# Move the V bias into the output bias, the V copy to ScalarE, and one rotary add in four from GpSimd to VectorE

A Trainium2 kernel in raw Bass, reviewed for correctness before it was run.

## The reference

~~~python
import numpy as np
import jax
import jax.numpy as jnp
def _softmax(x, axis=-1):
    return jax.nn.softmax(x, axis=axis)
def _gelu(x):
    return jax.nn.gelu(x, approximate=True)
def _silu(x):
    return jax.nn.silu(x)
def _sigmoid(x):
    return jax.nn.sigmoid(x)
def _layernorm(x, axis=-1, eps=1e-05):
    m = jnp.mean(x, axis=axis, keepdims=True)
    v = jnp.var(x, axis=axis, keepdims=True)
    return (x - m) / jnp.sqrt(v + eps)
def _scatter_add(tgt, idx, src, axis=0):
    return tgt.at[idx].add(src)
def _segment_sum(src, seg, n):
    return jax.ops.segment_sum(src, seg, n)
kernel_name = 'mk_prb_d1_jaxref_r4_e74d09'
def setup_inputs(seed: int=0):
    np.random.seed(seed)
    _w = jnp.asarray
    def _L0_attn_setup():
        import jax, jax.numpy as jnp
        import numpy as np
        B, N, D, H = (4, 512, 256, 16)
        Dh = D // H
        ROPE_THETA = 10000.0
        def _rope(x):
            n, d = (x.shape[-2], x.shape[-1])
            inv_freq = 1.0 / ROPE_THETA ** (jnp.arange(0, d, 2, dtype=jnp.float32) / d)
            freqs = jnp.arange(n, dtype=jnp.float32)[:, None] * inv_freq[None, :]
            freqs = jnp.repeat(freqs, 2, axis=-1)
            cos, sin = (jnp.cos(freqs), jnp.sin(freqs))
            x1 = x[..., ::2]
            x2 = x[..., 1::2]
            rot = jnp.stack([-x2, x1], axis=-1).reshape(x.shape)
            return x * cos + rot * sin
        key = jax.random.key(seed)
        ks = jax.random.split(key, 9)
        s = 0.02
        return {'x': jax.random.normal(ks[0], (B, N, D), dtype=jnp.float32), 'Wq': jax.random.normal(ks[1], (D, D), dtype=jnp.float32) * s, 'bq': jax.random.normal(ks[2], (D,), dtype=jnp.float32) * s, 'Wk': jax.random.normal(ks[3], (D, D), dtype=jnp.float32) * s, 'bk': jax.random.normal(ks[4], (D,), dtype=jnp.float32) * s, 'Wv': jax.random.normal(ks[5], (D, D), dtype=jnp.float32) * s, 'bv': jax.random.normal(ks[6], (D,), dtype=jnp.float32) * s, 'Wo': jax.random.normal(ks[7], (D, D), dtype=jnp.float32) * s, 'bo': jax.random.normal(ks[8], (D,), dtype=jnp.float32) * s}
    _L0_attn_in = _L0_attn_setup()
    def _L0_ffn_setup():
        import jax, jax.numpy as jnp
        import numpy as np
        import math
        D_IN = 256
        FEATURES = (1024, 1024, 256)
        BATCH, SEQ = (8, 512)
        def _conn_dense(kernel_bool, x):
            w = jnp.where(kernel_bool, jnp.float32(1.0), jnp.float32(-1.0))
            return x @ w
        key = jax.random.key(seed)
        kx, kk0, kk1, kk2 = jax.random.split(key, 4)
        x = jax.random.normal(kx, (BATCH, SEQ, D_IN), dtype=jnp.float32)
        k0 = jax.random.randint(kk0, (2 * D_IN, FEATURES[0]), 0, 2).astype(jnp.bool_)
        k1 = jax.random.randint(kk1, (FEATURES[0], FEATURES[1]), 0, 2).astype(jnp.bool_)
        k2 = jax.random.randint(kk2, (FEATURES[1], FEATURES[2]), 0, 2).astype(jnp.bool_)
        s0 = jnp.asarray(1.0 / math.sqrt(2 * D_IN), dtype=jnp.float32)
        s1 = jnp.asarray(1.0 / math.sqrt(FEATURES[0]), dtype=jnp.float32)
        s2 = jnp.asarray(1.0 / math.sqrt(FEATURES[1]), dtype=jnp.float32)
        return {'x': x, 'k0': k0, 'k1': k1, 'k2': k2, 's0': s0, 's1': s1, 's2': s2}
    _L0_ffn_in = _L0_ffn_setup()
    _d = {'L0_attn_x': _L0_attn_in['x'], 'L0_attn_Wq': _L0_attn_in['Wq'], 'L0_attn_bq': _L0_attn_in['bq'], 'L0_attn_Wk': _L0_attn_in['Wk'], 'L0_attn_bk': _L0_attn_in['bk'], 'L0_attn_Wv': _L0_attn_in['Wv'], 'L0_attn_bv': _L0_attn_in['bv'], 'L0_attn_Wo': _L0_attn_in['Wo'], 'L0_attn_bo': _L0_attn_in['bo'], 'L0_ffn_k0': _L0_ffn_in['k0'], 'L0_ffn_k1': _L0_ffn_in['k1'], 'L0_ffn_k2': _L0_ffn_in['k2'], 'L0_ffn_s0': _L0_ffn_in['s0'], 'L0_ffn_s1': _L0_ffn_in['s1'], 'L0_ffn_s2': _L0_ffn_in['s2']}
    _x0 = _d['L0_attn_x']
    _d['L0_attn_x'] = jax.random.normal(jax.random.fold_in(jax.random.key(seed), 1), (4, 2048, 256), dtype=_x0.dtype)
    del _x0
    return _d
def reference(L0_attn_x, L0_attn_Wq, L0_attn_bq, L0_attn_Wk, L0_attn_bk, L0_attn_Wv, L0_attn_bv, L0_attn_Wo, L0_attn_bo, L0_ffn_k0, L0_ffn_k1, L0_ffn_k2, L0_ffn_s0, L0_ffn_s1, L0_ffn_s2):
    def _L0_attn_ref(x, Wq, bq, Wk, bk, Wv, bv, Wo, bo):
        import jax, jax.numpy as jnp
        import numpy as np
        B, N, D, H = (4, 512, 256, 16)
        Dh = D // H
        ROPE_THETA = 10000.0
        def _rope(x):
            n, d = (x.shape[-2], x.shape[-1])
            inv_freq = 1.0 / ROPE_THETA ** (jnp.arange(0, d, 2, dtype=jnp.float32) / d)
            freqs = jnp.arange(n, dtype=jnp.float32)[:, None] * inv_freq[None, :]
            freqs = jnp.repeat(freqs, 2, axis=-1)
            cos, sin = (jnp.cos(freqs), jnp.sin(freqs))
            x1 = x[..., ::2]
            x2 = x[..., 1::2]
            rot = jnp.stack([-x2, x1], axis=-1).reshape(x.shape)
            return x * cos + rot * sin
        b, n, d = x.shape
        split = lambda t: t.reshape(b, n, H, Dh).transpose(0, 2, 1, 3)
        q = split(x @ Wq + bq)
        k = split(x @ Wk + bk)
        v = split(x @ Wv + bv)
        q = _rope(q)
        k = _rope(k)
        scores = jnp.einsum('bhnd,bhmd->bhnm', q, k) / jnp.sqrt(jnp.float32(d))
        weights = jax.nn.softmax(scores, axis=-1)
        inter = jnp.einsum('bhnm,bhmd->bhnd', weights, v)
        inter = inter.transpose(0, 2, 1, 3).reshape(b, n, d)
        return inter @ Wo + bo
    def _L0_ffn_ref(x, k0, k1, k2, s0, s1, s2):
        import jax, jax.numpy as jnp
        import numpy as np
        import math
        D_IN = 256
        FEATURES = (1024, 1024, 256)
        BATCH, SEQ = (8, 512)
        def _conn_dense(kernel_bool, x):
            w = jnp.where(kernel_bool, jnp.float32(1.0), jnp.float32(-1.0))
            return x @ w
        h = jnp.concatenate([x, -x], axis=-1)
        h = s0 * _conn_dense(k0, h)
        h = jax.nn.relu(h) * 2
        h = s1 * _conn_dense(k1, h)
        h = jax.nn.relu(h) * 2
        h = s2 * _conn_dense(k2, h)
        return h
    x = L0_attn_x
    xn = _layernorm(x, axis=-1)
    x = x + _L0_attn_ref(xn, L0_attn_Wq, L0_attn_bq, L0_attn_Wk, L0_attn_bk, L0_attn_Wv, L0_attn_bv, L0_attn_Wo, L0_attn_bo) + _L0_ffn_ref(xn, L0_ffn_k0, L0_ffn_k1, L0_ffn_k2, L0_ffn_s0, L0_ffn_s1, L0_ffn_s2)
    return x
_drawn_inputs = setup_inputs
def setup_inputs(seed=0):
    import zlib
    import numpy as np
    out = dict(_drawn_inputs(seed))
    spreads = {}
    factors = {'L0_attn_Wq': 8.0,
     'L0_attn_bq': 8.0,
     'L0_attn_Wk': 8.0,
     'L0_attn_bk': 8.0,
     'L0_attn_Wv': 8.0,
     'L0_attn_bv': 8.0,
     'L0_attn_Wo': 8.0,
     'L0_attn_bo': 6.527}
    for name, (base, spread) in spreads.items():
        noise = np.random.default_rng([zlib.crc32(name.encode()), seed]).standard_normal(out[name].shape)
        drawn = base * np.exp(spread * noise) if base else spread * noise
        out[name] = jnp.asarray(drawn.astype(out[name].dtype))
    for name, factor in factors.items():
        out[name] = (out[name] * factor).astype(out[name].dtype)
    return out
~~~

## The kernel before

This version passed the check below.

Parts that the change does not touch are left out, as marked.

~~~python
from contextlib import ExitStack
import numpy as np
import concourse.bass as bass
from concourse import mybir
ALU = mybir.AluOpType
ACT = mybir.ActivationFunctionType
AX = mybir.AxisListType
F32 = mybir.dt.float32
F32R = mybir.dt.float32r
BF16 = mybir.dt.bfloat16
U8 = mybir.dt.uint8
I32 = mybir.dt.int32
P = 128
B, N, D, H = 4, 2048, 256, 16
DH = D // H
T = B * N
G = B * H
F = 1024
C = 512
NC = T // C
CB = N // C
TT = C // P
DT = D // P
FT = F // P
KT = N // P
PARTS = 3
AUG = 6 * DH
ROWS = AUG + PARTS
EPS = 1e-5
SCALE = 1.0 / float(np.sqrt(np.float32(D)))
SAFE = 40.0
THETA = 10000.0
HEADS = 4
PASSES = G // HEADS
STEPS = HEADS * KT
PBUF = 4
BANKS = 3
FFN_FROM = 2
PIECES = 4
ACT_TURN = 25
SPLIT_AT = 44
SUMS = 2 * FT
GROUPS = SUMS + TT
# ... lines 44 to 62 left out
TURNS, ENDS, ORDER = zip(*(turns(p) for p in (False, True)))
# ... lines 64 to 69 left out
def prepare(nc, a, w, scratch):
    ctx = ExitStack()
    with ctx:
        def sb(name, shape, dt):
            return ctx.enter_context(nc.sbuf_tensor(name, shape, dt))
        def sem(name):
            return ctx.enter_context(nc.semaphore(name))
# ... lines 77 to 87 left out
        xnT = sb("xnT", [P, 2, DT, C], F32)
        cos = sb("cos", [P, N], F32)
        sin = sb("sin", [P, N], F32)
        wqk = sb("wqk", [P, 2, DT, D], F32)
        wv = sb("wv", [P, DT, D], F32)
        bqk = sb("bqk", [P, 2, DT], F32)
        bv = sb("bv", [P, D], F32)
        ident = sb("ident", [P, P], F32)
        per_head_f = sb("per_head_f", [P, 32], F32)
        per_head = sb("per_head", [P, 32], BF16)
        qk = sb("qk", [P, 4, C], F32)
        swapped = sb("swapped", [P, 2, C], F32)
        by_cos = sb("by_cos", [P, 2, C], F32)
        turned = sb("turned", [P, 2, C], F32)
        rest = sb("rest", [P, 2, C], F32)
# ... lines 103 to 125 left out
        ps_t = ctx.enter_context(nc.psum_tensor("ps_t", [P, DT, C], F32))
        ps_p = ctx.enter_context(nc.psum_tensor("ps_p", [P, 2, C], F32))
        ps_v = ctx.enter_context(nc.psum_tensor("ps_v", [P, TT, D], F32))
        ps_n = ctx.enter_context(nc.psum_tensor("ps_n", [P, 2, C], F32))
# ... lines 130 to 142 left out
        signs_ready = sem("signs_ready")
        d0_ready = sem("d0_ready")
        xn_ready = sem("xn_ready")
        xn_used = sem("xn_used")
        xnT_ready = sem("xnT_ready")
        xnT_stored = [sem(f"xnT_stored{u}") for u in range(2)]
        proj_ready = sem("proj_ready")
        qk_ready = sem("qk_ready")
        square_ready = sem("square_ready")
        v_done = sem("v_done")
        norm_done = sem("norm_done")
        v_ready = sem("v_ready")
        v_stored = [sem(f"v_stored{u}") for u in range(2)]
        swap_begun = sem("swap_begun")
        swap_done = sem("swap_done")
        turn_step = sem("turn_step")
        turn_done = sem("turn_done")
        split_step = sem("split_step")
        parts_ready = sem("parts_ready")
        parts_stored = [sem(f"parts_stored{u}") for u in range(2)]
        norm_used = sem("norm_used")
# ... lines 164 to 178 left out
        def _(sp):
            sp.dma_start(ident[:], a["ident"]).then_inc(ident_loaded, 16)
            for n, name in enumerate(("Wq", "Wk")):
                sp.dma_start(wqk[:, n], a[name].rearrange("(k p) n -> p k n", p=P)).then_inc(weights_loaded, 16)
            for n, name in enumerate(("bq", "bk")):
                sp.dma_start(bqk[:, n], a[name].rearrange("(m p) -> p m", p=P), allow_slow_non_contiguous=True).then_inc(weights_loaded, 16)
            sp.dma_start(per_head_f[:], a["per_head"]).then_inc(weights_loaded, 16)
            sp.dma_start(wv[:], a["Wv"].rearrange("(k p) n -> p k n", p=P)).then_inc(weights_loaded, 16)
            sp.dma_start(bv[:], a["bv"].rearrange("(o n) -> o n", o=1).broadcast_to([P, D])).then_inc(weights_loaded, 16)
            sp.dma_start(cos[:], a["cos"]).then_inc(tables_loaded, 16)
            sp.dma_start(sin[:], a["sin"]).then_inc(tables_loaded, 16)
            for n, name in enumerate(("s0", "s1", "s2")):
                sp.dma_start(s_in[:, n:n + 1], a[name].broadcast_to([P, 1])).then_inc(ffn_loaded, 16)
            sp.dma_start(k0[:], a["k0"].rearrange("(k p) n -> p k n", p=P)).then_inc(ffn_loaded, 16)
            sp.dma_start(k1[:], a["k1"].rearrange("(k p) n -> p k n", p=P)).then_inc(ffn_loaded, 16)
            sp.dma_start(k2[:], a["k2"].rearrange("(k p) n -> p k n", p=P)).then_inc(ffn_loaded, 16)
            sp.wait_ge(consts_ready, 1)
            sp.dma_start(scratch["shift"][1:PARTS].rearrange("a g n -> (a g) n"), zero[:]).then_inc(fill_stored, 16)
            sp.sem_inc(xnT_stored[0], 16)
            sp.sem_inc(xnT_stored[1], 16)
            for u in range(2):
                sp.sem_inc(v_stored[u], 16)
                sp.sem_inc(parts_stored[u], 16)
            with sp.Fori(0, B) as b:
                for r in range(CB):
                    u = r % 2
                    sp.wait_ge(xnT_ready, 4 * b + (r + 1))
                    sp.dma_start(xnT_out[4 * b + r], xnT[:, u]).then_inc(xnT_stored[u], 16)
                    for j in range(4):
                        sp.wait_ge(parts_ready, 16 * b + (4 * r + j + 3))
                        sp.dma_start((q_out if j < DT else k_out)[b, j % DT, r], parts[:, j % 2]).then_inc(parts_stored[j % 2], 16)
                    sp.dma_start(v_out[b, r], v_sb[:, u].rearrange("p h t d -> p h (t d)")).then_inc(v_stored[u], 16)
            sp.wait_ge(fill_ready, 2)
            sp.dma_start(scratch["shift"][0], fill[:]).then_inc(fill_stored, 16)
            sp.wait_ge(fill_stored, 32)
            for u in range(2):
                sp.wait_ge(xnT_stored[u], 16 * (NC // 2 + 1))
                sp.wait_ge(v_stored[u], 16 * (NC // 2 + 1))
                sp.wait_ge(parts_stored[u], 16 * (2 * NC + 1))
        @block.scalar
        def _(act):
            for u in range(2):
                act.dma_start(x_chunk[:, u], x_c[0, u]).then_inc(chunk_loaded[u], 16)
            def deviation(n, u):
                act.wait_ge(var_ready, n + 1)
                nc.scalar.activation(std[:, u], var[:, u], ACT.Sqrt, bias=eps[:, 0:1], scale=1.0 / D).then_inc(std_ready, 1)
            def normalise(b, r):
                u = r % 2
                act.wait_ge(ln_ready, 4 * b + (r + 1))
                act.wait_ge(xn_used, 4 * b + (r + 1))
                for t in range(TT):
                    last = nc.scalar.activation(xn[:, u, t], x_chunk[:, u, t], ACT.Identity,
                                                bias=shift_ln[:, u, t:t + 1], scale=rstd[:, u, t:t + 1])
                last.then_inc(xn_ready, 1)
            def load_x(b, r, then):
                u = r % 2
                act.wait_ge(xn_ready, 4 * b + (r + 1))
                act.dma_start(x_chunk[:, u], x_c[then[0], then[1]]).then_inc(chunk_loaded[u], 16)
            def transposed(b, r):
                u = r % 2
                act.wait_ge(xn_used, 4 * b + (r + 3))
                act.wait_ge(xnT_stored[u], 32 * b + 16 * (r // 2 + 1))
                nc.scalar.activation(xnT[:, u].rearrange("p k n -> p (k n)"), ps_t[:].rearrange("p k n -> p (k n)"),
                                     ACT.Copy).then_inc(xnT_ready, 1)
            act.sem_inc(xn_used, 2)
            act.sem_inc(square_ready, 2)
            deviation(0, 0)
            normalise(0, 0)
            load_x(0, 0, (0, 2))
            deviation(1, 1)
            transposed(0, 0)
            def batch(b, last_batch):
                for r in range(CB):
                    act.wait_ge(weights_loaded, 16 * 7)
                    for j in range(4):
                        if j == 2 and exists(last_batch, r, 1):
                            normalise(*ahead(b, r, 1))
                            if exists(last_batch, r, 3):
                                load_x(*ahead(b, r, 1), ahead(b, r, 3))
                        bias = bqk[:, j // DT, j % DT:j % DT + 1]
                        act.wait_ge(proj_ready, 16 * b + (4 * r + j + 1))
                        act.wait_ge(turn_done, 16 * b + (4 * r + j + 1))
                        nc.scalar.activation(qk[:, j], ps_p[:, j % 2], ACT.Identity, bias=bias).then_inc(qk_ready, 1)
                        if j == 0:
                            act.wait_ge(norm_done, 4 * b + (r + 1))
                        nc.scalar.activation(square[:, j], ps_p[:, j % 2], ACT.Square, bias=bias).then_inc(square_ready, 1)
                    if exists(last_batch, r, 1):
                        transposed(*ahead(b, r, 1))
                    if exists(last_batch, r, 2):
                        deviation(4 * b + (r + 2), r % 2)
                    if last_batch:
                        part = slice(r * FT // CB, (r + 1) * FT // CB)
                        if r < DT:
                            nc.scalar.activation(w["w0"][:, r], d0[:, r], ACT.Copy, scale=sign[:, 0:1])
                        nc.scalar.activation(w["w1"][:, part].rearrange("p k n -> p (k n)"), k1[:, part].rearrange("p k n -> p (k n)"),
                                             ACT.Identity, bias=sign_n[:, 1:2], scale=sign2[:, 1:2])
                        nc.scalar.activation(w["w2"][:, part].rearrange("p k n -> p (k n)"), k2[:, part].rearrange("p k n -> p (k n)"),
                                             ACT.Identity, bias=minus_one[:, 0:1], scale=2.0)
            with act.Fori(0, B - 1) as b:
                batch(b, False)
            act.wait_ge(d0_ready, 1)
            act.wait_ge(signs_ready, 1)
            act.wait_ge(ffn_loaded, 16 * 6)
            batch(B - 1, True)
            act.wait_ge(bound2_ready, 1)
            nc.scalar.activation(bound[:], bound2[:], ACT.Sqrt).then_inc(bound_ready, 1)
        @block.tensor
        def _(pe):
            def turn(b, r):
                u = r % 2
                pe.wait_ge(xn_ready, 4 * b + (r + 1))
                for t in range(TT):
                    for k in range(DT):
                        last = nc.tensor.transpose(ps_t[:, k, t * P:(t + 1) * P], xn[:, u, t, k * P:(k + 1) * P], ident[:])
                last.then_inc(xn_used, 1)
            def batch(b, last_batch):
                for r in range(CB):
                    u = r % 2
                    pe.wait_ge(weights_loaded, 16 * 7)
                    pe.wait_ge(xnT_ready, 4 * b + (r + 1))
                    for j in range(4):
                        pe.wait_ge(square_ready, 16 * b + (4 * r + j + 1))
                        for k in range(DT):
                            last = nc.tensor.matmul(ps_p[:, j % 2], wqk[:, j // DT, k, (j % DT) * P:(j % DT + 1) * P], xnT[:, u, k],
                                                    start=(k == 0), stop=(k == DT - 1))
                        last.then_inc(proj_ready, 1)
                    if exists(last_batch, r, 1):
                        turn(*ahead(b, r, 1))
                    pe.wait_ge(v_ready, 4 * b + (r + 1))
                    for t in range(TT):
                        for k in range(DT):
                            last = nc.tensor.matmul(ps_v[:, t], xnT[:, u, k, t * P:(t + 1) * P], wv[:, k],
                                                    start=(k == 0), stop=(k == DT - 1))
                    last.then_inc(v_done, 1)
                    pe.wait_ge(consts_ready, 1)
                    pe.wait_ge(square_ready, 16 * b + (4 * r + 6))
# ... lines 315 to 324 left out
            pe.wait_ge(worst_ready, 1)
            nc.tensor.transpose(ps_t[0:1, 0, 0:P], worst[:], ident[:]).then_inc(worst_turned, 1)
            pe.wait_ge(bound_ready, 1)
            nc.tensor.matmul(ps_t[0:G, 1, 0:1], ones[:], bound[:], start=True, stop=True).then_inc(bound_spread, 1)
        @block.gpsimd
        def _(pool):
            pool.wait_ge(tables_loaded, 32)
            pool.sem_inc(turn_done, 4)
            with pool.Fori(0, B) as b:
                for r in range(CB):
                    for j in range(4):
                        at = slice(r * C, (r + 1) * C)
                        n = 4 * r + j
                        pool.wait_ge(qk_ready, 16 * b + (n + 1))
                        nc.gpsimd.tensor_tensor(by_cos[:, j % 2], qk[:, j], cos[:, at], ALU.mult).then_inc(turn_step, 1)
                        pool.wait_ge(swap_done, 16 * b + (n + 1))
                        nc.gpsimd.tensor_tensor(swapped[:, j % 2], swapped[:, j % 2], sin[:, at], ALU.mult).then_inc(turn_step, 1)
                        pool.wait_ge(turn_step, 32 * b + (2 * n + 2))
                        pool.wait_ge(parts_ready, 16 * b + (n + 1))
                        nc.gpsimd.tensor_tensor(turned[:, j % 2], by_cos[:, j % 2], swapped[:, j % 2], ALU.add).then_inc(turn_done, 1)
        @block.vector
        def _(dve):
            steps = [0]
            def done(ins, on=None):
                steps[0] += 1
                ins.then_inc(bound_step, 1)
# ... lines 351 to 359 left out
            def sums(bb, rr):
# ... lines 361 to 368 left out
                nc.vector.tensor_tensor(diff[:, u], even, odd, ALU.subtract)
                nc.vector.tensor_tensor(var[:, u], stats[:, u, :, 2], stats[:, u, :, 5], ALU.add).then_inc(stat_step, 1)
                dve.wait_ge(stat_step, 2 * n + 1)
                nc.vector.scalar_tensor_tensor(out=diff[:, u], in0=diff[:, u], scalar=D / 4.0, in1=diff[:, u],
                                               op0=ALU.mult, op1=ALU.mult).then_inc(stat_step, 1)
                dve.wait_ge(stat_step, 2 * n + 2)
                nc.vector.tensor_tensor(var[:, u], var[:, u], diff[:, u], ALU.add).then_inc(var_ready, 1)
            def factors(bb, rr):
                u, n = rr % 2, 4 * bb + rr
                dve.wait_ge(std_ready, n + 1)
                nc.vector.reciprocal(rstd[:, u], std[:, u]).then_inc(rstd_done, 1)
                dve.wait_ge(rstd_done, n + 1)
                nc.vector.scalar_tensor_tensor(out=shift_ln[:, u], in0=mean2[:, u], scalar=-0.5, in1=rstd[:, u],
                                               op0=ALU.mult, op1=ALU.mult).then_inc(ln_ready, 1)
            sums(0, 0)
            factors(0, 0)
            dve.wait_ge(weights_loaded, 16 * 7)
            nc.vector.tensor_copy(per_head[:], per_head_f[:]).then_inc(consts_ready, 1)
            dve.wait_ge(ffn_loaded, 16 * 6)
            nc.vector.tensor_tensor(d0[:], k0[:, 0:DT], k0[:, DT:2 * DT], ALU.subtract).then_inc(d0_ready, 1)
            done(nc.vector.tensor_scalar(sign2[:], s_in[:], 0.0, 2.0, ALU.is_ge, ALU.mult))
            done(nc.vector.tensor_scalar(sign[:], sign2[:], -1.0, None, ALU.add))
            done(nc.vector.tensor_tensor(size[:], s_in[:], sign[:], ALU.mult))
            done(nc.vector.tensor_scalar(sign2[:], sign[:], 2.0, None, ALU.mult))
            done(nc.vector.tensor_scalar(scale01[:], size[:, 0:1], size[:, 1:2], 8.0, ALU.mult, ALU.mult))
            done(nc.vector.tensor_tensor(w["scale"][:], scale01[:], s_in[:, 2:3], ALU.mult))
            nc.vector.tensor_scalar(sign_n[:], sign[:], -1.0, None, ALU.mult).then_inc(signs_ready, 1)
            def swap(b, n):
                dve.wait_ge(qk_ready, 16 * b + (n + 1))
                dve.wait_ge(turn_done, 16 * b + (n + 3))
                dve.sem_inc(swap_begun, 1)
                nc.vector.stream_shuffle(swapped[:, n % 2], qk[:, n % 4], [i ^ 1 for i in range(32)]).then_inc(swap_done, 1)
            def keep_norms(b, r):
                dve.wait_ge(norm_done, 4 * b + (r + 2))
                dve.wait_ge(norm_used, 4 * b + (r + 2))
                nc.vector.tensor_tensor(norms[:], norms[:], ps_n[:, r % 2], ALU.max).then_inc(norm_used, 1)
            def split(b, n):
                x, p = turned[:, n % 2], parts[:, n % 2]
                dve.wait_ge(turn_done, 16 * b + (n + 5))
                dve.wait_ge(parts_stored[n % 2], 128 * b + 16 * (n // 2 + 1))
                nc.vector.tensor_copy(p[:, 0], x).then_inc(split_step, 1)
                dve.wait_ge(split_step, 48 * b + (3 * n + 1))
                nc.vector.tensor_tensor(rest[:, n % 2], x, p[:, 0], ALU.subtract).then_inc(split_step, 1)
                dve.wait_ge(split_step, 48 * b + (3 * n + 2))
                nc.vector.tensor_copy(p[:, 1], rest[:, n % 2]).then_inc(split_step, 1)
                dve.wait_ge(split_step, 48 * b + (3 * n + 3))
                nc.vector.tensor_tensor(p[:, 2], rest[:, n % 2], p[:, 1], ALU.subtract).then_inc(parts_ready, 1)
            def bound_scores():
                dve.wait_ge(worst_turned, 1)
                done(nc.vector.tensor_copy(worst_row[:], ps_t[0:1, 0, 0:P]))
                done(nc.vector.tensor_tensor(prod[:], worst_row[:, 0:P // 2], worst_row[:, P // 2:P], ALU.mult))
                nc.vector.tensor_reduce(bound2[:], prod[:], AX.X, ALU.max).then_inc(bound2_ready, 1)
                dve.wait_ge(bound2_ready, 1)
                nc.vector.tensor_scalar(w["loose"][:], bound2[:], (SAFE / SCALE) ** 2, 0.0, ALU.is_le, ALU.is_equal).then_inc(fill_ready, 1)
            def spread_bound():
                dve.wait_ge(bound_spread, 1)
                done(nc.vector.tensor_scalar(bcol[:], ps_t[0:G, 1, 0:1], -1.0, None, ALU.mult))
                nc.vector.tensor_scalar(fill[:], zero[0:G], bcol[:, 0:1], None, ALU.add).then_inc(fill_ready, 1)
            def batch(b, last_batch):
                for r in range(CB):
# ... lines 429 to 436 left out
                    if not another:
                        keep_norms(b, r)
                        dve.wait_ge(norm_used, NC + 2)
                        nc.vector.tensor_reduce(worst[:], norms[:], AX.X, ALU.max).then_inc(worst_ready, 1)
                        split(b, n + 2)
                        bound_scores()
                    else:
                        split(b, n + 2)
                    if exists(last_batch, r, 2):
                        factors(*ahead(b, r, 2))
                    dve.wait_ge(v_done, 4 * b + (r + 1))
                    dve.wait_ge(v_stored[u], 32 * b + 16 * (r // 2 + 1))
                    for t in range(TT):
                        last = nc.vector.tensor_tensor(v_sb[:, u, :, t], ps_v[:, t].rearrange("p (h d) -> p h d", d=DH),
                                                       bv[:].rearrange("p (h d) -> p h d", d=DH), ALU.add)
                    last.then_inc(v_ready, 1)
                    if another:
                        keep_norms(b, r)
                        swap(b, n + 4)
                    split(b, n + 3)
                    if another:
                        swap(b, n + 5)
                    else:
                        spread_bound()
            sums(0, 1)
            factors(0, 1)
            swap(0, 0)
            swap(0, 1)
            with dve.Fori(0, B - 1) as b:
                batch(b, False)
            batch(B - 1, True)
def maxima(nc, w, scratch):
    ctx = ExitStack()
    with ctx:
        def sb(name, shape, dt):
            return ctx.enter_context(nc.sbuf_tensor(name, shape, dt))
        def sem(name):
            return ctx.enter_context(nc.semaphore(name))
# ... lines 475 to 479 left out
        ps = ctx.enter_context(nc.psum_tensor("ps_max", [P, 2, N], F32))
# ... lines 481 to 489 left out
        def _(sp):
            loose = sp.value_load(w["loose"][0:1, 0:1], min_val=0, max_val=1)
            with sp.If(loose > 0):
                with sp.Fori(0, G) as g:
# ... lines 494 to 496 left out
                    for n in range(PARTS):
                        sp.dma_start(shift_out[g, n], parts[:, n], allow_slow_non_contiguous=True).then_inc(shift_stored, 16)
                sp.wait_ge(shift_stored, 16 * PARTS * (G + 1))
        @block.tensor
# ... lines 501 to 514 left out
        def _(dve):
            loose = dve.value_load(w["loose"][0:1, 0:1], min_val=0, max_val=1)
            with dve.If(loose > 0):
                dve.sem_inc(scores_used, 2)
                dve.sem_inc(shift_stored, 16 * PARTS)
                with dve.Fori(0, G) as g:
                    for t in range(KT):
                        dve.wait_ge(scores_ready, KT * g + (KT + t + 1))
                        nc.vector.tensor_reduce(least[:, t:t + 1], ps[:, t % 2], AX.X, ALU.max, negate=True).then_inc(scores_used, 1)
                    dve.wait_ge(scores_used, KT * g + (KT + 2))
                    dve.wait_ge(shift_stored, 16 * PARTS * g + 16 * PARTS)
                    nc.vector.tensor_copy(parts[:, 0], least[:]).then_inc(split_step, 1)
                    dve.wait_ge(split_step, 3 * g + 1)
                    nc.vector.tensor_tensor(rest[:], least[:], parts[:, 0], ALU.subtract).then_inc(split_step, 1)
                    dve.wait_ge(split_step, 3 * g + 2)
                    nc.vector.tensor_copy(parts[:, 1], rest[:]).then_inc(split_step, 1)
                    dve.wait_ge(split_step, 3 * g + 3)
                    nc.vector.tensor_tensor(parts[:, 2], rest[:], parts[:, 1], ALU.subtract).then_inc(shift_ready, 1)
K_LOADS = (0, 3), (0, 2), (0, 1)
Q_LOADS = (0, 3), (1, 2), (2, 1)
LOADS = len(K_LOADS) + len(Q_LOADS)
def load_rows(nc, sp, scratch, g, q_rows, k_rows, loaded):
    k_head, q_head = (scratch[name].rearrange("a (g d) n -> g a d n", d=DH) for name in ("k", "q"))
    row = 0
    for (k_from, count), (part, _) in zip(K_LOADS, Q_LOADS):
        to = slice(row, row + count * DH)
        sp.dma_start(k_rows[to, :], k_head[g, k_from:k_from + count]).then_inc(loaded, 16)
        sp.dma_start(q_rows[to, :], q_head[g, part:part + 1].broadcast_to([count, DH, N])).then_inc(loaded, 16)
        row += count * DH
def attend(nc, a, w, scratch, out):
    ctx = ExitStack()
    with ctx:
        def sb(name, shape, dt):
            return ctx.enter_context(nc.sbuf_tensor(name, shape, dt))
        def sem(name):
            return ctx.enter_context(nc.semaphore(name))
# ... lines 551 to 561 left out
        h1_lo = sb("h1_lo", [P, FT, C], F32R)
        h2_hi = sb("h2_hi", [P, FT, C], F32R)
        h2_lo = sb("h2_lo", [P, FT, C], F32R)
        rest = sb("rest_sum", [P, TT, D], F32)
        bo = sb("bo", [P, D], F32)
        wo = sb("wo", [P, DT, D], F32)
        headsT = sb("headsT", [P, DT, C], F32)
        y = sb("y", [P, TT, D], F32)
        last_headsT = probs[:, :, 0:DT * C].rearrange("p r (k n) -> p r k n", k=DT)
        last_y = probs[:, :, DT * C:DT * C + TT * D].rearrange("p r (t d) -> p r t d", t=TT)
        ps_s = ctx.enter_context(nc.psum_tensor("ps_s", [P, 2, 2, C], F32))
        ps_o = ctx.enter_context(nc.psum_tensor("ps_o", [P, C], F32))
        ps_f = ctx.enter_context(nc.psum_tensor("ps_f", [P, BANKS, C], F32))
        rows_loaded = [sem(f"rows_loaded{u}") for u in range(2)]
        v_loaded = [sem(f"v_loaded{u}") for u in range(2)]
        consts_loaded = sem("out_consts_loaded")
        xT_loaded = sem("xT_loaded")
        x_loaded = sem("x_loaded")
        y_loaded = sem("y_loaded")
        last_loaded = [sem(f"last_loaded{r}") for r in range(CB)]
        rows_set = sem("rows_set")
        turn_begun = sem("turn_begun")
        place_begun = sem("place_begun")
        v_placed = sem("v_placed")
        scores_ready = sem("scores_ready")
        probs_ready = sem("probs_ready")
        pv_done = sem("pv_done")
# ... lines 589 to 614 left out
        def _(sp):
# ... lines 616 to 620 left out
            def store_head(i, j):
                u = j % 2
                sp.wait_ge(heads_ready, HEADS * i + (j + 1))
                for c in range(CB):
                    sp.dma_start(out_rows[HEADS * i + j, :, c * C:(c + 1) * C], heads[32 * c:32 * c + DH, u]).then_inc(heads_stored[u], 16)
            def one_pass(b, r, last):
                i = CB * b + r
# ... lines 628 to 639 left out
                for j in range(HEADS):
# ... lines 641 to 651 left out
                    if j == 2 and projects:
                        sp.wait_ge(group_used, groups_before(i, True) + (ORDER[True][GROUPS + TT - 1] + 1 + BANKS))
                        sp.sem_inc(turn_begun, 1)
                        sp.dma_start(y_out[b - 1, r], y[:]).then_inc(y_stored, 16)
# ... lines 656 to 661 left out
            load_head(0, 0)
            load_v(0, 0)
            sp.dma_start(xT[:], xT_src[0, 0]).then_inc(xT_loaded, 16)
            load_head(1, 1)
            load_v(1, 1)
            sp.dma_start(bo[:], a["bo"].rearrange("(o n) -> o n", o=1).broadcast_to([P, D])).then_inc(consts_loaded, 16)
            sp.dma_start(wo[:], a["Wo"].rearrange("(k p) n -> p k n", p=P)).then_inc(consts_loaded, 16)
            sp.sem_inc(rest_stored, 16)
            sp.sem_inc(y_stored, 16)
            sp.sem_inc(heads_stored[0], 16 * CB)
            sp.sem_inc(heads_stored[1], 16 * CB)
            for r in range(CB):
                one_pass(0, r, False)
# ... lines 675 to 689 left out
        @block.scalar
        def _(act):
            def exponentials(i, s):
                for half in range(2):
                    act.wait_ge(scores_ready, 2 * STEPS * i + (2 * s + half + 1))
                    if half == 0:
                        act.wait_ge(pv_done, STEPS * i + (s + 1))
                    nc.scalar.activation(probs[:, s % PBUF, half * 2 * C:(half + 1) * 2 * C],
                                         ps_s[:, half].rearrange("p c n -> p (c n)"), ACT.Exp, scale=SCALE).then_inc(probs_ready, 1)
            for s in range(ACT_TURN):
                exponentials(0, s)
# ... lines 701 to 706 left out
        def _(pe):
# ... lines 708 to 764 left out
                    if s < STEPS or not last:
                        scores(i, s + 1)
                    weigh(i, s - 2)
                    weigh(i, s - 1)
            pe.sem_inc(pv_done, PBUF)
            pe.wait_ge(rows_set, 1)
            pe.wait_ge(consts_loaded, 32)
            scores(0, 0)
            scores(0, 1)
            with pe.Fori(0, CB) as i:
                one_pass(i, False)
            with pe.Fori(CB, PASSES - 1) as i:
                one_pass(i, True)
            one_pass(PASSES - 1, True, last=True)
            pe.wait_ge(group_used, groups_before(PASSES, True) + BANKS)
            pe.wait_ge(raw_ready, G + 2)
            for r in range(CB):
                pe.wait_ge(last_loaded[r], 32)
                for t in range(TT):
                    if r > 0:
                        pe.wait_ge(last_ready, TT * (r - 1) + t + 1)
                    bank = (ps_f[:, t] if t < BANKS else ps_o)[:, 0:D]
                    for k in range(DT):
                        last = nc.tensor.matmul(bank, last_headsT[:, r, k, t * P:(t + 1) * P], wo[:, k], start=(k == 0), stop=(k == DT - 1))
                    last.then_inc(last_done, 1)
        @block.gpsimd
        def _(pool):
            nc.gpsimd.memset(k_rows[AUG:ROWS, :, :], 1.0).then_inc(rows_set, 1)
            pool.wait_ge(rows_set, 1)
            nc.gpsimd.memset(v_ones[:], 1.0).then_inc(rows_set, 1)
            pool.wait_ge(rows_set, 2)
            pool.sem_inc(probs_ready, 2)
            pool.wait_ge(consts_loaded, 32)
            def place(i, j):
                u = j % 2
                pool.wait_ge(v_loaded[u], 32 * i + 16 * (j // 2 + 1))
                pool.wait_ge(raw_ready, HEADS * i + (j + 1))
                pool.sem_inc(place_begun, 1)
                nc.gpsimd.tensor_copy(v_ones[:, u, :, 0:DH], v_in[:, u]).then_inc(v_placed, 1)
            def one_pass(i, last=False):
                for j in range(HEADS):
# ... lines 806 to 808 left out
                    if j == 0:
                        pool.wait_ge(x_loaded, 16 * i + 16)
                        for t in range(TT):
                            add = nc.gpsimd.tensor_tensor(rest[:, t], rest[:, t], bo[:], ALU.add)
                        add.then_inc(rest_ready, 1)
                    pool.wait_ge(sums_inverted, PIECES * HEADS * i + PIECES * (j + 1))
                    nc.gpsimd.tensor_tensor(heads[:, u], heads[:, u], sums[:, u], ALU.mult).then_inc(heads_ready, 1)
            place(0, 0)
            with pool.Fori(0, PASSES - 1) as i:
# ... lines 818 to 820 left out
        def _(dve):
            def finish(i, j):
# ... lines 823 to 827 left out
                dve.sem_inc(tail_begun, 1)
                nc.vector.stream_shuffle(sums[:, u], heads[:, u], [DH] * 32).then_inc(sums_spread, 1)
            def invert(i, j, piece):
                at = sums[:, j % 2, piece * (C // PIECES):(piece + 1) * (C // PIECES)]
                dve.wait_ge(sums_spread, HEADS * i + (j + 1))
                nc.vector.reciprocal(at, at).then_inc(sums_inverted, 1)
            def take(i, projects, n):
# ... lines 835 to 837 left out
                if n < SUMS:
                    hi, lo = ((h1_hi, h1_lo), (h2_hi, h2_lo))[n // FT]
                    hi, lo = hi[:, n % FT], lo[:, n % FT]
                    nc.vector.tensor_scalar(hi, ps_f[:, bank], 0.0, None, ALU.max).then_inc(high_ready, 1)
                    dve.wait_ge(high_ready, SUMS * i + (n + 1))
                    nc.vector.scalar_tensor_tensor(out=lo, in0=ps_f[:, bank], scalar=0.0, in1=hi.bitcast(F32),
                                                   op0=ALU.max, op1=ALU.subtract).then_inc(group_used, 1)
                elif n < GROUPS:
                    t = n - SUMS
                    if t == 0:
                        dve.wait_ge(rest_ready, i + 1)
                    nc.vector.scalar_tensor_tensor(out=rest[:, t], in0=ps_f[:, bank, 0:D], scalar=w["scale"][:, 0:1], in1=rest[:, t],
                                                   op0=ALU.mult, op1=ALU.add).then_inc(group_used, 1)
                else:
                    t = n - GROUPS
                    if t == 0:
                        dve.wait_ge(y_loaded, 32 * i - 32 * (CB - 1))
                    nc.vector.tensor_tensor(y[:, t], ps_f[:, bank, 0:D], y[:, t], ALU.add).then_inc(group_used, 1)
            def split(i):
                dve.wait_ge(xT_loaded, 16 * i + 16)
                nc.vector.tensor_copy(xT_hi[:], xT[:]).then_inc(xT_high, 1)
                dve.wait_ge(xT_high, i + 1)
                nc.vector.tensor_tensor(xT_lo[:], xT[:], xT_hi[:].bitcast(F32), ALU.subtract).then_inc(xT_split, 1)
            def one_pass(i, projects, last=False):
                for s in range(FFN_FROM, STEPS + FFN_FROM, 2):
# ... lines 863 to 867 left out
                        invert(i, s // KT - 1, s % KT // 2 - 1)
                    if s == SPLIT_AT and not last:
                        split(i + 1)
                for piece in range(PIECES):
                    invert(i, HEADS - 1, piece)
            dve.sem_inc(raw_ready, 2)
            dve.sem_inc(group_used, BANKS)
            split(0)
            with dve.Fori(0, CB) as i:
                one_pass(i, False)
            with dve.Fori(CB, PASSES - 1) as i:
                one_pass(i, True)
            one_pass(PASSES - 1, True, last=True)
            for r in range(CB):
                for t in range(TT):
                    bank = (ps_f[:, t] if t < BANKS else ps_o)[:, 0:D]
                    dve.wait_ge(last_done, TT * r + t + 1)
                    nc.vector.tensor_tensor(last_y[:, r, t], bank, last_y[:, r, t], ALU.add).then_inc(last_ready, 1)
def layer(nc, a, out):
    def dram(name, shape, dt):
        return nc.dram_tensor(name, shape, dt, kind="Internal").ap()
# ... lines 889 to 897 left out
    with ExitStack() as ctx:
        w = {
            "w0": ctx.enter_context(nc.sbuf_tensor("ffn_w0", [P, DT, F], F32R)),
            "w1": ctx.enter_context(nc.sbuf_tensor("ffn_w1", [P, FT, F], F32R)),
            "w2": ctx.enter_context(nc.sbuf_tensor("ffn_w2", [P, FT, D], F32R)),
            "scale": ctx.enter_context(nc.sbuf_tensor("ffn_scale", [P, 1], F32)),
            "loose": ctx.enter_context(nc.sbuf_tensor("loose", [1, 1], I32)),
# ... lines 905 to 908 left out
def tables():
# ... lines 910 to 912 left out
    cos = np.tile(np.cos(angle), (P // DH, 1)).astype(np.float32)
    sin = np.tile(np.sin(angle) * sign, (P // DH, 1)).astype(np.float32)
    same = (np.arange(P)[:, None] // DH == np.arange(32)[None, :] // (32 * DH // P)).astype(np.float32)
    return {"cos": cos, "sin": sin, "ident": np.eye(P, dtype=np.float32), "per_head": same}
INPUTS = {"x": "L0_attn_x", "Wq": "L0_attn_Wq", "bq": "L0_attn_bq", "Wk": "L0_attn_Wk", "bk": "L0_attn_bk", "Wv": "L0_attn_Wv",
          "bv": "L0_attn_bv", "Wo": "L0_attn_Wo", "bo": "L0_attn_bo", "k0": "L0_ffn_k0", "k1": "L0_ffn_k1", "k2": "L0_ffn_k2",
          "s0": "L0_ffn_s0", "s1": "L0_ffn_s1", "s2": "L0_ffn_s2"}
def kernel(**inputs):
# ... lines 921 to 931 left out
    for name, x in arrays.items():
        args[name[3:]] = nc.dram_tensor(name, x.shape, mybir.dt.from_np(x.dtype), kind="ExternalInput").ap()
    out = nc.dram_tensor("out_y", (B, N, D), F32, kind="ExternalOutput").ap()
# ... lines 935 to 938 left out
~~~

## The change

The change rebalances the preparation phase. ScalarE now evacuates the V projection from PSUM in one activation, VectorE takes one of every four rotary additions from GpSimd, and the FFN sign arithmetic runs after the first swaps, so the first chunks start sooner. Because softmax weights sum to one, the V bias is dropped from V and applied once as `bv @ Wo` added to `bo`. That product is made at the start of `attend` by a small matmul over a broadcast copy of `bv`.

~~~diff
--- before.py
+++ after.py
@@ -26,8 +26,9 @@
 PARTS = 3
 AUG = 6 * DH
 ROWS = AUG + PARTS
 EPS = 1e-5
+ADDED = 2
 SCALE = 1.0 / float(np.sqrt(np.float32(D)))
 SAFE = 40.0
 THETA = 10000.0
 HEADS = 4
@@ -90,9 +91,8 @@
         sin = sb("sin", [P, N], F32)
         wqk = sb("wqk", [P, 2, DT, D], F32)
         wv = sb("wv", [P, DT, D], F32)
         bqk = sb("bqk", [P, 2, DT], F32)
-        bv = sb("bv", [P, D], F32)
         ident = sb("ident", [P, P], F32)
         per_head_f = sb("per_head_f", [P, 32], F32)
         per_head = sb("per_head", [P, 32], BF16)
         qk = sb("qk", [P, 4, C], F32)
@@ -151,8 +151,9 @@
         square_ready = sem("square_ready")
         v_done = sem("v_done")
         norm_done = sem("norm_done")
         v_ready = sem("v_ready")
+        store_begun = sem("store_begun")
         v_stored = [sem(f"v_stored{u}") for u in range(2)]
         swap_begun = sem("swap_begun")
         swap_done = sem("swap_done")
         turn_step = sem("turn_step")
@@ -183,9 +184,8 @@
             for n, name in enumerate(("bq", "bk")):
                 sp.dma_start(bqk[:, n], a[name].rearrange("(m p) -> p m", p=P), allow_slow_non_contiguous=True).then_inc(weights_loaded, 16)
             sp.dma_start(per_head_f[:], a["per_head"]).then_inc(weights_loaded, 16)
             sp.dma_start(wv[:], a["Wv"].rearrange("(k p) n -> p k n", p=P)).then_inc(weights_loaded, 16)
-            sp.dma_start(bv[:], a["bv"].rearrange("(o n) -> o n", o=1).broadcast_to([P, D])).then_inc(weights_loaded, 16)
             sp.dma_start(cos[:], a["cos"]).then_inc(tables_loaded, 16)
             sp.dma_start(sin[:], a["sin"]).then_inc(tables_loaded, 16)
             for n, name in enumerate(("s0", "s1", "s2")):
                 sp.dma_start(s_in[:, n:n + 1], a[name].broadcast_to([P, 1])).then_inc(ffn_loaded, 16)
@@ -206,8 +206,10 @@
                     sp.dma_start(xnT_out[4 * b + r], xnT[:, u]).then_inc(xnT_stored[u], 16)
                     for j in range(4):
                         sp.wait_ge(parts_ready, 16 * b + (4 * r + j + 3))
                         sp.dma_start((q_out if j < DT else k_out)[b, j % DT, r], parts[:, j % 2]).then_inc(parts_stored[j % 2], 16)
+                    sp.wait_ge(v_ready, 4 * b + (r + 2))
+                    sp.sem_inc(store_begun, 1)
                     sp.dma_start(v_out[b, r], v_sb[:, u].rearrange("p h t d -> p h (t d)")).then_inc(v_stored[u], 16)
             sp.wait_ge(fill_ready, 2)
             sp.dma_start(scratch["shift"][0], fill[:]).then_inc(fill_stored, 16)
             sp.wait_ge(fill_stored, 32)
@@ -244,13 +246,13 @@
             act.sem_inc(square_ready, 2)
             deviation(0, 0)
             normalise(0, 0)
             load_x(0, 0, (0, 2))
+            transposed(0, 0)
             deviation(1, 1)
-            transposed(0, 0)
             def batch(b, last_batch):
                 for r in range(CB):
-                    act.wait_ge(weights_loaded, 16 * 7)
+                    act.wait_ge(weights_loaded, 16 * 6)
                     for j in range(4):
                         if j == 2 and exists(last_batch, r, 1):
                             normalise(*ahead(b, r, 1))
                             if exists(last_batch, r, 3):
@@ -263,8 +265,12 @@
                             act.wait_ge(norm_done, 4 * b + (r + 1))
                         nc.scalar.activation(square[:, j], ps_p[:, j % 2], ACT.Square, bias=bias).then_inc(square_ready, 1)
                     if exists(last_batch, r, 1):
                         transposed(*ahead(b, r, 1))
+                    act.wait_ge(v_done, 4 * b + (r + 1))
+                    act.wait_ge(v_stored[r % 2], 32 * b + 16 * (r // 2 + 1))
+                    nc.scalar.activation(v_sb[:, r % 2].rearrange("p h t d -> p t h d"), ps_v[:].rearrange("p t (h d) -> p t h d", d=DH),
+                                         ACT.Copy).then_inc(v_ready, 1)
                     if exists(last_batch, r, 2):
                         deviation(4 * b + (r + 2), r % 2)
                     if last_batch:
                         part = slice(r * FT // CB, (r + 1) * FT // CB)
@@ -293,9 +299,9 @@
                 last.then_inc(xn_used, 1)
             def batch(b, last_batch):
                 for r in range(CB):
                     u = r % 2
-                    pe.wait_ge(weights_loaded, 16 * 7)
+                    pe.wait_ge(weights_loaded, 16 * 6)
                     pe.wait_ge(xnT_ready, 4 * b + (r + 1))
                     for j in range(4):
                         pe.wait_ge(square_ready, 16 * b + (4 * r + j + 1))
                         for k in range(DT):
@@ -335,13 +341,19 @@
                     for j in range(4):
                         at = slice(r * C, (r + 1) * C)
                         n = 4 * r + j
                         pool.wait_ge(qk_ready, 16 * b + (n + 1))
+                        if j == ADDED + 1:
+                            pool.wait_ge(turn_done, 16 * b + (n + 3))
                         nc.gpsimd.tensor_tensor(by_cos[:, j % 2], qk[:, j], cos[:, at], ALU.mult).then_inc(turn_step, 1)
                         pool.wait_ge(swap_done, 16 * b + (n + 1))
                         nc.gpsimd.tensor_tensor(swapped[:, j % 2], swapped[:, j % 2], sin[:, at], ALU.mult).then_inc(turn_step, 1)
+                        if j == ADDED:
+                            continue
                         pool.wait_ge(turn_step, 32 * b + (2 * n + 2))
                         pool.wait_ge(parts_ready, 16 * b + (n + 1))
+                        if j == ADDED + 1:
+                            pool.wait_ge(turn_done, 16 * b + (n + 4))
                         nc.gpsimd.tensor_tensor(turned[:, j % 2], by_cos[:, j % 2], swapped[:, j % 2], ALU.add).then_inc(turn_done, 1)
         @block.vector
         def _(dve):
             steps = [0]
@@ -381,19 +393,10 @@
                 nc.vector.scalar_tensor_tensor(out=shift_ln[:, u], in0=mean2[:, u], scalar=-0.5, in1=rstd[:, u],
                                                op0=ALU.mult, op1=ALU.mult).then_inc(ln_ready, 1)
             sums(0, 0)
             factors(0, 0)
-            dve.wait_ge(weights_loaded, 16 * 7)
+            dve.wait_ge(weights_loaded, 16 * 6)
             nc.vector.tensor_copy(per_head[:], per_head_f[:]).then_inc(consts_ready, 1)
-            dve.wait_ge(ffn_loaded, 16 * 6)
-            nc.vector.tensor_tensor(d0[:], k0[:, 0:DT], k0[:, DT:2 * DT], ALU.subtract).then_inc(d0_ready, 1)
-            done(nc.vector.tensor_scalar(sign2[:], s_in[:], 0.0, 2.0, ALU.is_ge, ALU.mult))
-            done(nc.vector.tensor_scalar(sign[:], sign2[:], -1.0, None, ALU.add))
-            done(nc.vector.tensor_tensor(size[:], s_in[:], sign[:], ALU.mult))
-            done(nc.vector.tensor_scalar(sign2[:], sign[:], 2.0, None, ALU.mult))
-            done(nc.vector.tensor_scalar(scale01[:], size[:, 0:1], size[:, 1:2], 8.0, ALU.mult, ALU.mult))
-            done(nc.vector.tensor_tensor(w["scale"][:], scale01[:], s_in[:, 2:3], ALU.mult))
-            nc.vector.tensor_scalar(sign_n[:], sign[:], -1.0, None, ALU.mult).then_inc(signs_ready, 1)
             def swap(b, n):
                 dve.wait_ge(qk_ready, 16 * b + (n + 1))
                 dve.wait_ge(turn_done, 16 * b + (n + 3))
                 dve.sem_inc(swap_begun, 1)
@@ -403,8 +406,13 @@
                 dve.wait_ge(norm_used, 4 * b + (r + 2))
                 nc.vector.tensor_tensor(norms[:], norms[:], ps_n[:, r % 2], ALU.max).then_inc(norm_used, 1)
             def split(b, n):
                 x, p = turned[:, n % 2], parts[:, n % 2]
+                if n % 4 == ADDED:
+                    dve.wait_ge(turn_done, 16 * b + (n + 4))
+                    dve.wait_ge(turn_step, 32 * b + (2 * n + 2))
+                    dve.wait_ge(parts_ready, 16 * b + (n + 1))
+                    nc.vector.tensor_tensor(x, by_cos[:, n % 2], swapped[:, n % 2], ALU.add).then_inc(turn_done, 1)
                 dve.wait_ge(turn_done, 16 * b + (n + 5))
                 dve.wait_ge(parts_stored[n % 2], 128 * b + 16 * (n // 2 + 1))
                 nc.vector.tensor_copy(p[:, 0], x).then_inc(split_step, 1)
                 dve.wait_ge(split_step, 48 * b + (3 * n + 1))
@@ -443,14 +451,8 @@
                     else:
                         split(b, n + 2)
                     if exists(last_batch, r, 2):
                         factors(*ahead(b, r, 2))
-                    dve.wait_ge(v_done, 4 * b + (r + 1))
-                    dve.wait_ge(v_stored[u], 32 * b + 16 * (r // 2 + 1))
-                    for t in range(TT):
-                        last = nc.vector.tensor_tensor(v_sb[:, u, :, t], ps_v[:, t].rearrange("p (h d) -> p h d", d=DH),
-                                                       bv[:].rearrange("p (h d) -> p h d", d=DH), ALU.add)
-                    last.then_inc(v_ready, 1)
                     if another:
                         keep_norms(b, r)
                         swap(b, n + 4)
                     split(b, n + 3)
@@ -461,8 +463,17 @@
             sums(0, 1)
             factors(0, 1)
             swap(0, 0)
             swap(0, 1)
+            dve.wait_ge(ffn_loaded, 16 * 6)
+            nc.vector.tensor_tensor(d0[:], k0[:, 0:DT], k0[:, DT:2 * DT], ALU.subtract).then_inc(d0_ready, 1)
+            done(nc.vector.tensor_scalar(sign2[:], s_in[:], 0.0, 2.0, ALU.is_ge, ALU.mult))
+            done(nc.vector.tensor_scalar(sign[:], sign2[:], -1.0, None, ALU.add))
+            done(nc.vector.tensor_tensor(size[:], s_in[:], sign[:], ALU.mult))
+            done(nc.vector.tensor_scalar(sign2[:], sign[:], 2.0, None, ALU.mult))
+            done(nc.vector.tensor_scalar(scale01[:], size[:, 0:1], size[:, 1:2], 8.0, ALU.mult, ALU.mult))
+            done(nc.vector.tensor_tensor(w["scale"][:], scale01[:], s_in[:, 2:3], ALU.mult))
+            nc.vector.tensor_scalar(sign_n[:], sign[:], -1.0, None, ALU.mult).then_inc(signs_ready, 1)
             with dve.Fori(0, B - 1) as b:
                 batch(b, False)
             batch(B - 1, True)
 def maxima(nc, w, scratch):
@@ -564,8 +575,10 @@
         h2_lo = sb("h2_lo", [P, FT, C], F32R)
         rest = sb("rest_sum", [P, TT, D], F32)
         bo = sb("bo", [P, D], F32)
         wo = sb("wo", [P, DT, D], F32)
+        bv = sb("bv", [P, DT], F32)
+        bv_wide = sb("bv_wide", [P, DT, P], F32)
         headsT = sb("headsT", [P, DT, C], F32)
         y = sb("y", [P, TT, D], F32)
         last_headsT = probs[:, :, 0:DT * C].rearrange("p r (k n) -> p r k n", k=DT)
         last_y = probs[:, :, DT * C:DT * C + TT * D].rearrange("p r (t d) -> p r t d", t=TT)
@@ -578,8 +591,11 @@
         xT_loaded = sem("xT_loaded")
         x_loaded = sem("x_loaded")
         y_loaded = sem("y_loaded")
         last_loaded = [sem(f"last_loaded{r}") for r in range(CB)]
+        bv_spread = sem("bv_spread")
+        bias_made = sem("bias_made")
+        bias_ready = sem("bias_ready")
         rows_set = sem("rows_set")
         turn_begun = sem("turn_begun")
         place_begun = sem("place_begun")
         v_placed = sem("v_placed")
@@ -664,8 +680,9 @@
             sp.dma_start(xT[:], xT_src[0, 0]).then_inc(xT_loaded, 16)
             load_head(1, 1)
             load_v(1, 1)
             sp.dma_start(bo[:], a["bo"].rearrange("(o n) -> o n", o=1).broadcast_to([P, D])).then_inc(consts_loaded, 16)
+            sp.dma_start(bv[:], a["bv"].rearrange("(k p) -> p k", p=P), allow_slow_non_contiguous=True).then_inc(consts_loaded, 16)
             sp.dma_start(wo[:], a["Wo"].rearrange("(k p) n -> p k n", p=P)).then_inc(consts_loaded, 16)
             sp.sem_inc(rest_stored, 16)
             sp.sem_inc(y_stored, 16)
             sp.sem_inc(heads_stored[0], 16 * CB)
@@ -767,11 +784,15 @@
                     weigh(i, s - 2)
                     weigh(i, s - 1)
             pe.sem_inc(pv_done, PBUF)
             pe.wait_ge(rows_set, 1)
-            pe.wait_ge(consts_loaded, 32)
+            pe.wait_ge(consts_loaded, 48)
             scores(0, 0)
             scores(0, 1)
+            pe.wait_ge(bv_spread, 1)
+            for k in range(DT):
+                last = nc.tensor.matmul(ps_f[:, 0, 0:D], bv_wide[:, k], wo[:, k], start=(k == 0), stop=(k == DT - 1))
+            last.then_inc(bias_made, 1)
             with pe.Fori(0, CB) as i:
                 one_pass(i, False)
             with pe.Fori(CB, PASSES - 1) as i:
                 one_pass(i, True)
@@ -793,9 +814,9 @@
             pool.wait_ge(rows_set, 1)
             nc.gpsimd.memset(v_ones[:], 1.0).then_inc(rows_set, 1)
             pool.wait_ge(rows_set, 2)
             pool.sem_inc(probs_ready, 2)
-            pool.wait_ge(consts_loaded, 32)
+            pool.wait_ge(bias_ready, 1)
             def place(i, j):
                 u = j % 2
                 pool.wait_ge(v_loaded[u], 32 * i + 16 * (j // 2 + 1))
                 pool.wait_ge(raw_ready, HEADS * i + (j + 1))
@@ -870,10 +891,17 @@
                         split(i + 1)
                 for piece in range(PIECES):
                     invert(i, HEADS - 1, piece)
             dve.sem_inc(raw_ready, 2)
+            dve.wait_ge(consts_loaded, 48)
+            for k in range(DT):
+                last = nc.vector.tensor_copy(bv_wide[:, k], bv[:, k:k + 1].broadcast_to([P, P]))
+            last.then_inc(bv_spread, 1)
+            split(0)
+            dve.wait_ge(bias_made, 1)
+            nc.vector.tensor_tensor(bo[:], bo[:], ps_f[:, 0, 0:D], ALU.add).then_inc(bias_ready, 1)
+            dve.wait_ge(bias_ready, 1)
             dve.sem_inc(group_used, BANKS)
-            split(0)
             with dve.Fori(0, CB) as i:
                 one_pass(i, False)
             with dve.Fori(CB, PASSES - 1) as i:
                 one_pass(i, True)
~~~

## The check

The check is the build for the chip, then a run in the instruction-level simulator with its race detector on. The run must end, and the outputs must be finite and agree with the reference within bounds. The ways it can end:

A. it passes
B. a data race: two accesses to the same memory (SBUF, PSUM or DRAM) that nothing orders, a PSUM bank conflict among them
C. a semaphore race: a wait that different increments can meet, or an increment or clear that is not ordered with a wait and can change what the wait sees
D. deadlock or hang: instructions wait on each other for ever, whether the build finds the cycle, the simulator stops, or the run times out
E. NaN or inf turns up in an output or on the way
F. wrong values: finite, but they differ from the reference by more than the check allows
G. a read of memory that was never written or still holds another tile's data, or an access out of bounds
H. the build refuses the kernel: no space, an operand or instruction that the hardware rules do not allow, or a check of the builder such as low-precision accumulation
I. the chip stops the program with an error

## The review, before the run

**`turn_done`, now raised by two engines (least trust).**
- GpSimd starts it at 4, and add n leaves it at n+5.
- For n=2, VectorE waits `16 * b + (n + 4)` = 6, which is GpSimd's add 1, then raises it to 7.
- For n=3, GpSimd waits `n + 4` = 7 before its own add, which gives 8.
- For n=6, VectorE waits 10 = 4 + six adds. The increments form one chain, so no wait can be met by an alternative increment.

**Buffers around the moved add.**
- `by_cos[:, 0]`: VectorE waits `turn_step` 2n+2 = 6, so both GpSimd products are finished. The next writer is n=4, after GpSimd has waited for 7.
- `by_cos[:, 1]` at n=3: the `continue` drops the `turn_step` wait at n=2. The added `turn_done` wait of n+3 = 6 covers add 1's read.
- `swapped[:, 0]`: swap n=4 waits `turn_done` 7, which is VectorE's own add.
- `turned[:, 0]`: `parts_ready` n+1 = 3 means split 0 is complete. GpSimd's add 4 waits 5, which means split 2 is complete.
- `qk[:, 2]`: ScalarE rewrites it at n=6 after 7, which implies that both readers finished.
- The split's copy reads `x` only after `turn_done` n+5, so the read after write on VectorE is covered.
- No cycle: VectorE's add 4r+2 needs add 4r+1, which needs split 4r-1 from the previous trip. GpSimd's add 4r+3 needs only split 4r+1 and that VectorE add.

**V copy on ScalarE.**
- PE's unchanged `v_ready` wait of 1 on the first trip implies an initial increment of 1. ScalarE's first increment follows `v_done`, hence PE's wait, so the two are ordered.
- SP waits `4 * b + (r + 2)`, and the last value is 17 = 1 + 16. This wait replaces an order that previously came through VectorE's program order and `parts_ready`.
- `v_sb` reuse: at r=2 ScalarE waits `v_stored[0]` 32, which is the start value plus the store of r=0.
- `ps_v` is protected by PE's wait on the previous copy.
- Both views are [128, 4, 16, 16] with three free dimensions. `transposed` already reads two PSUM banks in one activation.
- Deadlock: VectorE's `factors(r+2)` now also waits behind ScalarE's V copy r. That copy needs PE's V matmul r and the store of r-2, neither of which needs anything later on VectorE.

**Start of prepare.**
- `weights_loaded` now counts Wq, Wk, bq, bk, per_head and Wv: 6, matched in all three visible waits.
- `transposed(0, 0)` before `deviation(1, 1)` needs the transpose of chunk 0 and SP's starting increment of `xnT_stored[0]`, which stands behind `consts_ready`; neither needs `deviation(1, 1)`.
- The sign block stays outside the loop, so the counter behind `done` keeps its program order. ScalarE uses the results only in the last batch, after `d0_ready` and `signs_ready`.

**Bias in attend.**
- `consts_loaded` has three DMAs, and PE and VectorE both wait 48.
- `bv` as "(k p) -> p k" matches `wo` as "(k p) n -> p k n". Each `bv_wide[:, k]` is a [128, 128] stationary operand, so every output row is `bv @ Wo`.
- The matmul writes 256 fp32 columns of one bank with the usual start and stop flags.
- VectorE adds one PSUM and one SBUF input, within the one-PSUM-input rule of the Trainium skill's "PSUM — Partial Sum Buffer".
- `ps_f` bank 0: `group_used` gets its initial `BANKS` only after `bias_ready`, so no FFN group can overwrite the bias first.
- GpSimd reads `bo` only after `bias_ready`.
- No startup cycle: GpSimd raises `probs_ready` by 2 before its bias wait. PE can run `scores(0, 0)`, ScalarE's exponentials release `scores(0, 1)`, and then the bias matmul runs.

**Space.** The new tensors cost about 1 KiB per partition. Visible shapes plus guesses for the hidden ones give about 202 KiB against roughly 208 usable (the skill's "SBUF — State Buffer"). This is an estimate.

**Numerics.** The fold is exact except for rounding in the softmax normalisation. `rest` takes the new `bo` once per token chunk, so the bias is counted once.

Remaining doubt: hidden waits on old counts, the hidden starting increments, and the builder's view of the free-dimension broadcast and four-dimensional activation.

Chances: A 88%, B 3%, C 3%, D 2%, E 0.5%, F 1%, G 0.5%, H 1.5%, I 0.5%.

Forecast: A

## The result

The version passed the check.

## An earlier try

An earlier version of this change deadlocked:

~~~text
DeadlockException: Deadlock detected!
simulate(): machine quiescent with 15 timeline(s) still parked — deadlock:
  core 0 I-1056: parked on SemWait { wait: SyncWait { sync_type: semaphore, id: 133, ant_name: Some("turn_done"), wait_mode: sem_ge_reg, wait_value: None, wait_reg: Some("Pool_tmp_1053") }, receive_overhead_ns: 35 }
  core 0 I-1058: parked on DeviceAcquire { device: Engine { engine: Pool, component: WAIT_STAGE }, role: OTHER, parts: DeviceParts { mask: 65535, mode: 0 } }
  core 0 I-1304: parked on SemWait { wait: SyncWait { sync_type: semaphore, id: 133, ant_name: Some("turn_done"), wait_mode: sem_ge_reg, wait_value: None, wait_reg: Some("DVE_tmp_1301") }, receive_overhead_ns: 11 }
  core 0 I-340: parked on SemWait { wait: SyncWait { sync_type: semaphore, id: 109, ant_name: Some("var_ready"), wait_mode: sem_ge_reg, wait_value: None, wait_reg: Some("Activation_tmp_337") }, receive_overhead_ns: 8 }
  core 0 I-343: parked on DeviceAcquire { device: Engine { engine: Activation, component: WAIT_STAGE }, role: OTHER, parts: DeviceParts { mask: 65535, mode: 0 } }
[cut]
~~~

From that version to this one:

~~~diff
--- before.py
+++ after.py
@@ -21,19 +21,19 @@
 CB = N // C
 TT = C // P
 DT = D // P
 FT = F // P
 KT = N // P
 PARTS = 3
 AUG = 6 * DH
 ROWS = AUG + PARTS
 EPS = 1e-5
-ADDED = 1
+ADDED = 2
 SCALE = 1.0 / float(np.sqrt(np.float32(D)))
 SAFE = 40.0
 THETA = 10000.0
 HEADS = 4
 PASSES = G // HEADS
 STEPS = HEADS * KT
 PBUF = 4
 BANKS = 3
 FFN_FROM = 2
~~~

## Which parts matter

Each of these was run through the same check:

- the change without its part at lines 267 to 344 (from `if exists(last_batch, r, 2):`) of the kernel before: deadlocked ("DeadlockException: Deadlock detected! / simulate(): machine quiescent with 7 timeline(s) still parked — deadlock: /   core 0 I-1000: parked on SemWait { wait: SyncWait { sync_type: semaphore, id: 122, ant_name: Some("qk_ready"), wait_mode: sem_ge_reg, wait_value: None, wait_reg: Some("Pool_tmp_997") }, receive_overhead_ns: 35 }")
- the change without its part at lines 668 to 875 (from `sp.dma_start(wo[:], a["Wo"].rearrange("(k p) n -> p k n", p=P)).then_i`) of the kernel before: gave wrong values ("output 0 (4, 2048, 256): relative error 1.846e-01 (under 2e-2 is asked for); farthest at (1, 1138, 53): 1.8848700523376465 for 0.6747329235076904")

## Why

**The moved add holds because of where it sits in VectorE's own order.**
- GpSimd starts `turn_done` at 4, and add n of a batch leaves it at `16 * b + n + 5`.
- With `ADDED = 2`, VectorE makes add 4r+2 inside `split(b, n + 2)`, where `n`, set in lines not printed, must be 4r.
- After that split itself, the next printed wait of VectorE that needs that add is in `swap(b, n + 4)`. Its wait `dve.wait_ge(turn_done, 16 * b + (n + 3))` comes to 4r+7, exactly what add 4r+2 leaves.
- In the printed body `split(b, n + 2)` comes first and `swap(b, n + 4)` later. The producer precedes the waiter on one in-order engine.

**The earlier try differs in one line, `ADDED = 1`, and deadlocked.**
- The trace parks GpSimd and VectorE on `turn_done`, and ScalarE on `var_ready`.
- GpSimd waits on `turn_done` only at `j == ADDED + 1`, here add 4r+2. Its first wait, 4r+5, asks for its own earlier add 4r. The second, 4r+6, asks for VectorE's add 4r+1, so that one is stuck.
- The semaphore then stands at 4r+5. The wait before VectorE's add in `split`, `n + 4` for n = 4r+1, is also 4r+5 and is met.
- VectorE must therefore be held earlier in its order, by a wait for 4r+6 or more. `swap` of 4r+3 needs 4r+6; the swaps of 4r+4 and 4r+5 are printed later.
- So `swap(b, n + 3)` must stand before `split(b, n + 1)`. The waiter comes first, and the add that would release it comes later on the same engine. GpSimd waits for that add too.
- ScalarE's wait fits: `var_ready` is raised by `sums` on VectorE, which had not got that far.
- This order is inferred, since lines 429 to 436 are not printed.

**Increments from two engines.** VectorE waits `n + 4` before add 4r+2, and GpSimd waits `n + 4` before add 4r+3, so the adds form one chain. GpSimd's extra wait `n + 3` replaces the `turn_step` wait that `continue` skips, so `by_cos[:, 1]` is not overwritten while add 4r+1 reads it. Without GpSimd's `n + 4`, no printed wait would order its add 4r+3 after VectorE's add 4r+2; not run.

**Counts of loads.** `weights_loaded` now gets six DMAs, 96. The run without lines 267 to 344 keeps PE at `16 * 7` = 112, which never comes. PE then projects nothing, and GpSimd parks on `qk_ready`, as the trace says. That variant also lacks the V copy and the GpSimd changes, so it does not test those separately.

**V copy on ScalarE.** `act.wait_ge(v_done, ...)` orders it after the matmuls, and `v_stored` orders it after the earlier store from the same half. `sp.wait_ge(v_ready, 4 * b + (r + 2))` orders the new store after the copy. Without that last wait the store could read old `v_sb`; not run.

**Folded bias.** Softmax weights sum to one, so adding `bv @ Wo` to `bo` replaces adding `bv` to V. The run without lines 668 to 875 drops V's bias and never adds it back. Its relative error is 1.846e-01 against 2e-2, so the check sees this term and the full version supplies it correctly. VectorE raises `group_used` by `BANKS` only after `bias_ready`, which keeps FFN groups out of the PSUM bank being read. Raising it earlier would risk a race; not run.

**Not settled.** No run isolates the V copy, the move of the sign arithmetic or the order of `transposed` and `deviation`.

## On a chip

Nothing shown ran on a chip, so whether the rebalanced work is faster there is open. The moved add has two SBUF inputs, and the Trainium skill's "SBUF — State Buffer" says that such a VectorE instruction contends with GpSimd instructions that read SBUF, so some of the gain may be lost.

## The review in hindsight

The forecast was right. The chain of `turn_done` values was read correctly: VectorE waits 6 and raises to 7, GpSimd waits 7 and raises to 8. The bias section also held, and the run with that part left out confirms that the term is needed.

There is one real gap. The review wrote "swap n=4 waits `turn_done` 7, which is VectorE's own add", but treated it only as protection of `swapped[:, 0]`. Once an engine waits for its own increment, what matters is which stands first in its program, and the review did not place them. The printed lines settle it: `split(b, n + 2)` precedes `swap(b, n + 4)`.

The "No cycle" line followed `parts_ready` and `turn_done` but not `swap_done`. Its claim that GpSimd's add 4r+3 "needs only split 4r+1 and that VectorE add" leaves out `pool.wait_ge(swap_done, 16 * b + (n + 1))`, the edge through `swap` 4r+3. Swaps are the edge on which `ADDED = 1` must have failed, so the same argument would probably have cleared that version too.

## What to carry to other kernels

When a step moves from one engine to another, list every wait on the engine that receives it whose count needs that step's increment, and check that the step stands before each of them in program order. A wait that was harmless while another engine did the work can become a wait for the engine's own later instruction, and one constant that picks the step can decide it. When a load is removed from a counted group, change every wait on the count: a wait of 112 against six DMAs of 16 stops everything behind it. When a bias is folded into a later term, confirm that the check would notice its absence.
